# A change to a kernel

A Trainium2 kernel in raw Bass. Each change is traced through the code before it is run; then its result is given, and at the end why.

## The inputs

The reference program's inputs, by name, type and shape:

~~~text
x: float32 [4, 128, 512]
ctx_512: float32 [4, 2048, 256]
L0_xattn_Wq: float32 [512, 512]
L0_xattn_bq: float32 [512]
L0_xattn_Wk: float32 [256, 512]
L0_xattn_bk: float32 [512]
L0_xattn_Wv: float32 [256, 512]
L0_xattn_bv: float32 [512]
L0_attn_D: float32 [512]
L0_attn_Lambda_re: float32 [64]
L0_attn_Lambda_im: float32 [64]
L0_attn_log_dt: float32 [512]
L0_attn_W_re: float32 [512, 64]
L0_attn_W_im: float32 [512, 64]
L0_ffn_w_gate: float32 [512, 8]
L0_ffn_b_gate: float32 [8]
L0_ffn_W1: float32 [8, 512, 2048]
L0_ffn_b1: float32 [8, 2048]
L0_ffn_W2: float32 [8, 2048, 512]
L0_ffn_b2: float32 [8, 512]
~~~

## The kernel

This version passes the check below. Parts that the changes do not touch are left out, as marked.

~~~python
from contextlib import ExitStack
import concourse.bass as bass
from concourse import mybir
F32 = mybir.dt.float32
F32R = mybir.dt.float32r
I32 = mybir.dt.int32
U32 = mybir.dt.uint32
ALU = mybir.AluOpType
ACT = mybir.ActivationFunctionType
AX = mybir.AxisListType.X
P = 128
NB, LQ, D = 4, 128, 512
LK, DC = 2048, 256
NS = 64
NE, DM = 8, 2048
DCH, CCH, MCH = D // P, DC // P, DM // P
# ... lines 17 to 19 left out
AH, BL = 16, 8
HG = P // AH
MAXW = NE + (NB * LQ - NE) // P
HB_CH = 4
NB2 = 2
NSLOT = 8
# ... lines 26 to 32 stand in the diff
ROUND = 1.5 * 2.0 ** 23
TWO_PI = 6.283185307179586
# ... lines 35 to 46 stand in the diff
H_BANK, T_BANK, Y_BANK = (4, 5), (6, 7), 0
FILLS = [(S_BANK[d], ("wqk", d)) for d in range(DCH)]
FILLS += [((T0, T1, T2, O_BANK)[b], ("xnT", b)) for b in range(NB)]
FILLS += [(S_BANK[c], ("q", c)) for c in range(CCH)] + [(O_BANK, ("qb", 0))]
# ... lines 51 to 60 left out
FILLS += [(T1, ("uc", 0)), (T2, ("us", 0)), (T0, ("k2",)), (S_BANK[2], ("uc", 1)), (S_BANK[3], ("us", 1)),
# ... lines 62 to 64 left out
          (T1, ("lg", 2)), (T2, ("x2T", 3)), (T2, ("lg", 3)), (S_BANK[0], ("route",))]
FILLS += [(S_BANK[c], ("xs", c)) for c in range(DCH)]
FILL_NO = {}
FILL_COUNT = [0] * 8
for _bank, _what in FILLS:
    FILL_COUNT[_bank] += 1
    FILL_NO[_what] = (_bank, FILL_COUNT[_bank])
# ... lines 72 to 79 stand in the diff
        def sem(name):
            return stack.enter_context(nc.semaphore(name))
        bank = stack.enter_context(nc.psum_tensor("bank", [P, 8, 512], F32))
        def next_at():
# ... lines 84 to 90 stand in the diff
        hbuf = sb("hbuf", [P, 1024])
        late = sb("late", [P, 5 * D])
        kfreq = late[:, 0:2 * D].rearrange("p (k h) -> p k h", k=2)
        wri = late[:, 2 * D:4 * D].rearrange("p (k h) -> p k h", k=2)
        dt_sb = late[:, 4 * D:5 * D]
        xs_t = late[:].rearrange("p (c n) -> p c n", c=DCH)
        small = sb("small", [P, 1024])
        tab = sb("tab", [P, TABLE_COLS])
        cols = sb("cols", [P, COLS])
        icols = sb("icols", [P, 24], I32)
        def table(name):
            lo, hi = TABLES[name]
            return tab[:, lo:hi]
        ident, ones = table("ident"), table("ones")
# ... lines 105 to 108 left out
        b_tab = ring[:, 7, :].rearrange("p (b h) -> p b h", h=D)
        b_sin1 = ring[:, 6, :].rearrange("p (b h) -> p b h", h=D)
        k_parts = ring[:, 6, :].rearrange("p (b h) -> p b h", h=D)
        b_sin2 = work[:].rearrange("p (b h) -> p b h", h=D)
        xn2 = work[:, 0:2048].rearrange("p (b h) -> p b h", h=D)
        scratch = ring[:, 8:10, :].rearrange("p s n -> p (s n)")
        xn1 = scratch[:, 0:2048].rearrange("p (b h) -> p b h", h=D)
# ... lines 116 to 119 left out
        u_sb = scratch[:, 4096:6144].rearrange("p (b h) -> p b h", h=D)
# ... lines 121 to 124 left out
        def by_heads(v):
            return v.rearrange("p a h -> p (a h)").rearrange("p (g n) -> p g n", n=4 * HG)
        a_mags = [by_heads(v) for v in (u_sb, b_tab[:, 0:4, :], b_tab[:, 4:8, :], b_tab[:, 0:4, :])]
        def heads(v):
            return v.rearrange("p (g h) -> p g h", h=HG)
        def steps_of(first, last):
            return slice(HG * first, HG * last)
        wk_at = 4 * D - DCH * (DC + 1)
        wk_sb = late[:, wk_at:4 * D].rearrange("p (e c) -> p e c", e=DCH)
        spectra = [[half[:, i * D:(i + 1) * D] for i in range(4)] for half in (work[:, 2048:4096], probs)]
        bv_sb = scratch[0:1, 7168 + 2 * DC:8192]
        xn2_t = wri[:, 1, :].rearrange("p (c n) -> p c n", c=DCH)
# ... lines 137 to 149 stand in the diff
        x_lo = nc.alloc_sbuf_tensor_at("x_lo", [P, DCH, P], F32R, offset=work_at + 3584 * 4)
        h_hi = nc.alloc_sbuf_tensor_at("h_hi", [P, 2, HB_CH, P], F32R, offset=hbuf_at)
        h_lo = nc.alloc_sbuf_tensor_at("h_lo", [P, 2, HB_CH, P], F32R, offset=work_at + 1024 * 4)
        xn2_hi = [w_hi[:, 2 + b // 2, b % 2, :] for b in range(NB)]
        xn2_lo = [w_lo[:, 2 + b // 2, b % 2, :] for b in range(NB)]
        onehot = nc.alloc_sbuf_tensor_at("onehot", [P, NB, D], F32R, offset=work_at)
        _next = [0]
        def col(n):
            _next[0] += n
            assert _next[0] <= COLS
# ... lines 160 to 166 stand in the diff
        bkq_prod, bkq_sum = col(DCH), col(1)
        qbias, wqb, q_bk = col(3), col(DCH), col(NB)
        row_stats, nbias = col(2 * NB * NQ), col(NB)
        qmax, rsum = row_stats[:, 0:NB * NQ], row_stats[:, NB * NQ:]
        rmax, rmax_q, rtot = col(1), col(1), col(1)
        quarter = col(1)
        spare = row_stats
        logits = tab[:, TABLES["pick"][0]:TABLES["pick"][0] + NB * NE].rearrange("p (b e) -> p b e", e=NE)
        rt0 = TABLES["cos_f"][0]
        def route(i, n):
            return tab[:, rt0 + i:rt0 + i + n]
        lmax = route(0, 4)
        lsub = route(4, 32).rearrange("p (b e) -> p b e", e=NE)
        first = route(36, 32).rearrange("p (b e) -> p b e", e=NE)
# ... lines 181 to 187 stand in the diff
        cum9 = tab[:, rt1 + 40:rt1 + 49]
        slot_e = tab[:, rt1 + 57:rt1 + 89].rearrange("p (b e) -> p b e", e=NE)
        slot = tab[:, rt1 + 89:rt1 + 93]
        rt2 = TABLES["cos_t"][0]
# ... lines 192 to 198 left out
        row_i = icols[:, 17:21].bitcast(U32)
        wg_sb = sb("wg_sb", [P, DCH, NE])
        bg_sb = sb("bg_sb", [P, NE])
        d_sb = kfreq[0:1, 1, :]
        filled = [sem(f"bank{k}_filled") for k in range(8)]
        drained = [sem(f"bank{k}_drained") for k in range(8)]
        place_loaded = [sem(f"place{k}_loaded") for k in range(NSLOT)]
        params_loaded, tab_loaded, x_loaded = sem("params_loaded"), sem("tab_loaded"), sem("x_loaded")
        bkq_loaded = sem("bkq_loaded")
        qk_loaded, bv_loaded, wri_loaded = sem("qk_loaded"), sem("bv_loaded"), sem("wri_loaded")
        wv_loaded, gate_loaded, d_loaded = sem("wv_loaded"), sem("gate_loaded"), sem("d_loaded")
        bias_loaded = sem("bias_loaded")
        b2_loaded = [sem(f"b2_{i}_loaded") for i in range(NB2)]
        dve_step = sem("dve_step")
        dt_ready, step_mag_ready, step_ph_ready = sem("dt_ready"), sem("step_mag_ready"), sem("step_ph_ready")
        half_ready, zeros_ready = sem("half_ready"), sem("zeros_ready")
        a_mags_ready, b_mags_ready, a_mags_used = sem("a_mags_ready"), sem("b_mags_ready"), sem("a_mags_used")
        coarse_start = sem("coarse_start")
        a_phase_ready, b_phase_ready = sem("a_phase_ready"), sem("b_phase_ready")
        b_turned_ready = sem("b_turned_ready")
        turns_ready = sem("turns_ready")
        a_sin_ready, b_sin_ready = sem("a_sin_ready"), sem("b_sin_ready")
        b_tab_ready = sem("b_tab_ready")
        var_ready, rstd_ready = sem("var_ready"), sem("rstd_ready")
        xn1_ready, bkq_ready, rmax_ready = sem("xn1_ready"), sem("bkq_ready"), sem("rmax_ready")
        u_ready, xn2_ready = sem("u_ready"), sem("xn2_ready")
        xn2_hi_ready, xn2_lo_ready = sem("xn2_hi_ready"), sem("xn2_lo_ready")
        hot_ready, lsub_ready, lexp_ready = sem("hot_ready"), sem("lsub_ready"), sem("lexp_ready")
        windows_ready, rows_ready = sem("windows_ready"), sem("rows_ready")
        onehot_ready, pad_ready = sem("onehot_ready"), sem("pad_ready")
        x_hi_ready, xw_ready = sem("x_hi_ready"), sem("xw_ready")
        parts_used = sem("parts_used")
        hi_ready, lo_ready = sem("hi_ready"), sem("lo_ready")
        h_copied = [sem(f"h{p}_copied") for p in range(2)]
        t_filled = [sem(f"t{p}_filled") for p in range(2)]
        h_relu = [sem(f"h{p}_relu") for p in range(2)]
# ... lines 235 to 242 stand in the diff
            return j // NSLOT + (3 if weight_place(j) < NB else 1)
        def after_fill(eng, what):
            b, n = FILL_NO[what]
            eng.wait_ge(filled[b], n)
        def after_read(eng, what):
            b, n = FILL_NO[what]
            eng.wait_ge(drained[b], n)
        def may_fill(eng, what):
            b, n = FILL_NO[what]
            if n > 1:
                eng.wait_ge(drained[b], n - 1)
            return bank[:, b, :]
        def did_fill(ins, what):
            ins.then_inc(filled[FILL_NO[what][0]], 1)
        def may_read(eng, what):
            after_fill(eng, what)
            return bank[:, FILL_NO[what][0], :]
        def did_read(ins, what):
            ins.then_inc(drained[FILL_NO[what][0]], 1)
        def sorted_tokens(eng, c, copy):
            src = may_read(eng, ("xs", c))
# ... lines 264 to 267 left out
        def unit_of(e, n):
            what, i = BLOCKS[n // 2]
            return UNITS * e + (0 if what == "h" else 2) + i // 2
        def weight_part(e, n):
            what, i = BLOCKS[n // 2]
# ... lines 273 to 279 left out
        def wait_block(eng, w, what, i):
            back = i < 0
            n = 2 * BLOCKS.index((what, i % 4)) + 2
            eng.wait_ge(parts_used, PARTS * w + n + (0 if back else PARTS))
        def halved(n):
# ... lines 285 to 292 stand in the diff
        @block.sync
        def _(sp):
# ... lines 295 to 301 stand in the diff
                    .then_inc(place_loaded[2 * (b % 2)], 16)
            def load_context(b):
                sp.dma_start(ring[:, 2 * (b % 2) + 1, :], ctx[b].rearrange("(p k) c -> p (k c)", p=P)) \
                    .then_inc(place_loaded[2 * (b % 2) + 1], 16)
            load_turned(0)
            load_context(0)
            sp.dma_start(wv_sb, wv.rearrange("(c p) n -> p c n", p=P)).then_inc(wv_loaded, 16)
            load_turned(1)
            load_context(1)
            after_fill(sp, ("wqk", DCH - 1))
            sp.dma_start(wri, w_ri.rearrange("k n h -> n k h")).then_inc(wri_loaded, 16)
            sp.dma_start(d_sb, d_skip).then_inc(d_loaded, 16)
            after_fill(sp, ("q", CCH - 1))
            sp.dma_start(bv_sb, bv.rearrange("(o d) -> o d", o=1)).then_inc(bv_loaded, 16)
            after_fill(sp, ("s", 0, NQ - 1))
            load_turned(2)
            after_fill(sp, ("s", 1, NQ - 1))
            load_turned(3)
            after_fill(sp, ("pv", 0))
            load_context(2)
            after_fill(sp, ("pv", 1))
            load_context(3)
            def load_unit(j):
# ... lines 325 to 332 left out
                sp.dma_start(dst, src).then_inc(place_loaded[weight_place(j)], 16)
            for j in range(NSLOT):
                after_fill(sp, (("s", 2, NQ - 1), ("s", 3, NQ - 1), ("pv", 2), ("pv", 3), ("k1", K1 - 1), ("k1", K1 - 1),
                                ("k1", K1 - 1), ("k2",))[j])
                load_unit(j)
            sp.wait_ge(windows_ready, 1)
            last = [sp.value_load(win_i[0:1, e + 1:e + 2], min_val=0, max_val=MAXW) for e in range(NE)]
            def load_b2(e):
                sp.dma_start(b2_sb[e % NB2], b2[e].partition_broadcast(P)).then_inc(b2_loaded[e % NB2], 16)
            def next_b2(e):
                sp.wait_ge(y_added, last[e] + 1)
                sp.wait_ge(b2_loaded[e % NB2], 16 * (e // NB2 + 1))
                load_b2(e + NB2)
            after_fill(sp, ("xs", DCH - 1))
            for e in range(NB2):
                load_b2(e)
            for j in range(NSLOT, NE * UNITS):
                e, u = divmod(j - NSLOT, UNITS)
                if u == 0 and e > 0:
                    next_b2(e - 1)
                block = BLOCKS.index(("h" if u < 2 else "o", 2 * (u % 2) + 1))
                sp.wait_ge(parts_used, PARTS * last[e] + 2 * block + 2)
                sp.wait_ge(place_loaded[weight_place(j)], 16 * (weight_count(j) - 1))
# ... lines 356 to 365 stand in the diff
            act.dma_start(times_c, times).then_inc(params_loaded, 16)
            act.dma_start(bkq_sb, bkq.rearrange("(e p) k -> p e k", p=P)).then_inc(bkq_loaded, 16)
            act.dma_start(wg_sb[:], w_gate.rearrange("(c p) e -> p c e", p=P)).then_inc(gate_loaded, 16)
            act.dma_start(bg_sb[:], b_gate.partition_broadcast(P)).then_inc(gate_loaded, 16)
# ... lines 370 to 374 left out
            def turns(first, last):
                for i in range(first, last):
                    if i < AH:
                        dst, shift = a_tab[:, :, steps_of(i, i + 1)], phase_c[:, 0:1]
                    else:
                        dst, shift = heads(b_sin1[:, i - AH, :]), phase_c[:, 1:2]
                    ins = act.activation(dst, heads(dt_sb), ACT.Identity, scale=step_ph[:, i:i + 1], bias=shift)
                    if i % 2:
                        ins.then_inc(turns_ready, 1)
            def a_sines(i):
                act.wait_ge(a_phase_ready, 2 * i + 2)
                sines = a_tab[:, :, steps_of(max(4 * i, 1), 4 * i + 4)]
                act.activation(sines, sines, ACT.Sin, scale=-TWO_PI).then_inc(a_sin_ready, 1)
            def b_sines(i):
                act.wait_ge(b_turned_ready, 2 * i + 2)
                sines = b_sin1[:, max(4 * i, 1):4 * i + 4, :]
                act.activation(sines, sines, ACT.Sin, scale=-TWO_PI).then_inc(b_sin_ready, 1)
                act.wait_ge(half_ready, 2)
                sines = b_sin2[:, max(4 * i, 1):4 * i + 4, :]
                act.activation(sines, sines, ACT.Sin, scale=-TWO_PI, bias=quarter).then_inc(b_sin_ready, 1)
            def weights_copy(d):
                src = may_read(act, ("wqk", d))
                act.activation(wqk[:, d, :], src[:, 0:DC], ACT.Identity)
                if d == DCH - 1:
                    act.activation(qbias, src[:, DC + 4:DC + 7], ACT.Identity)
                did_read(act.activation(wqb[:, d:d + 1], src[:, DC:DC + 1], ACT.Identity), ("wqk", d))
            def turned_rows(b):
                src = may_read(act, ("xnT", b))
                did_read(act.activation(xn1_t[:, :, b * P:(b + 1) * P], src.rearrange("p (c n) -> p c n", c=DCH),
                                        ACT.Identity), ("xnT", b))
            turns(1, AH)
# ... lines 406 to 412 left out
            did_read(act.activation(q_t[:, 0, :], src, ACT.Identity, bias=qbias[:, 0:1]), ("q", 0))
            turns(AH + 1, AH + BL // 2)
            a_sines(1)
            a_sines(2)
            turns(AH + BL // 2, AH + BL)
# ... lines 418 to 427 left out
            def turned_gate_rows(b):
# ... lines 429 to 431 left out
                did_read(act.activation(xn2_t, src.rearrange("p (c n) -> p c n", c=DCH), ACT.Identity), ("x2T", b))
            def a_magnitudes(first, last):
                act.wait_ge(step_mag_ready, 1)
                for step in range(first, last):
# ... lines 436 to 439 left out
                    ins = act.activation(a_mags[i][:, :, steps_of(k, k + 1)], heads(dt_sb), ACT.Exp,
                                         scale=step_mag[:, step:step + 1])
                    if step % 4 == 3:
                        ins.then_inc(a_mags_ready, 1)
            def b_magnitudes(first, last):
                act.wait_ge(a_mags_used, 3 if first >= 4 else 4)
                for k in range(first, last):
                    if k == 0:
                        act.wait_ge(wri_loaded, 16)
                        act.activation(b_tab[0:NS, 0, :], wri[0:NS, 0, :], ACT.Identity)
                        ins = act.activation(b_tab[NS:P, 0, :], wri[NS:P, 1, :], ACT.Identity, scale=-1.0)
                    else:
                        ins = act.activation(b_tab[:, k, :], dt_sb, ACT.Exp, scale=step_mag[:, AH + k:AH + k + 1])
                    if k % 4 == 3:
                        ins.then_inc(b_mags_ready, 1)
            def turned_probs(b, j):
# ... lines 456 to 458 left out
                did_read(act.activation(probs_t[:, KPQ * j:KPQ * j + KPQ, :],
                                        src.rearrange("p (k n) -> p k n", k=KPQ), ACT.Identity),
# ... lines 461 to 506 left out
            did_read(act.activation(kfreq[:, 1, :], src, ACT.Identity), ("k3", 1))
            def rows_high(b):
                act.wait_ge(xn2_ready, b + 1)
                act.activation(xn2_hi[b], xn2[:, b, :], ACT.Identity).then_inc(xn2_hi_ready, 1)
# ... lines 511 to 519 left out
            for c in range(0, DCH, 2):
                sorted_tokens(act, c, lambda dst, src: act.activation(dst, src, ACT.Identity))
            def split_high(e, w, n):
                unit = unit_of(e, n)
                act.wait_ge(place_loaded[weight_place(unit)], 16 * weight_count(unit))
                act.wait_ge(parts_used, PARTS * (w + 1) + n - NSPLIT + 1)
                if n == 2:
                    after_fill(act, ("xs", DCH - 1))
                act.activation(w_hi[:, n % NSPLIT, :, :], weight_part(e, n), ACT.Identity).then_inc(hi_ready, 1)
# ... lines 529 to 535 stand in the diff
            def block_relu(e, w, k):
                block_may_relu(act, 0, w, k)
                for i in range(HB_CH):
                    m = 2 * HB_CH * k + i
                    ins = act.activation(hid[0][:, i * P:(i + 1) * P], bank[:, T_BANK[0], i * P:(i + 1) * P], ACT.Relu,
                                         bias=b1_sb[:, e, m:m + 1])
                ins.then_inc(h_relu[0], 1)
# ... lines 543 to 549 stand in the diff
            act.wait_ge(rows_sent, 32)
            for e in range(NE):
                with act.If(bounds[e] < bounds[e + 1]):
                    with act.Fori(bounds[e], bounds[e + 1]) as w:
                        for n in range(4):
                            split_high(e, w, n)
                        outputs_copy(w)
                        for n in range(4, 6):
                            split_high(e, w, n)
                        block_copy(w, 0)
                        for n in (7,):
                            split_high(e, w, n)
                        block_relu(e, w, 0)
                        block_high(w, 0)
                        for n in range(8, 10):
                            split_high(e, w, n)
                        block_high(w, 1)
# ... lines 567 to 577 stand in the diff
            steps = [0]
            def link(ins):
                steps[0] += 1
                ins.then_inc(dve_step, 1)
                dve.wait_ge(dve_step, steps[0])
            dve.memset(m_half, -0.5).then_inc(half_ready, 1)
            dve.memset(quarter, TWO_PI / 4).then_inc(half_ready, 1)
            dve.wait_ge(dt_ready, 2)
            dve.tensor_scalar(step_mag, step_l, decay, -1.0, ALU.mult, ALU.mult).then_inc(step_mag_ready, 1)
            dve.tensor_scalar(step_ph, step_l, lam_c[:, 1:2], 1.0 / TWO_PI, ALU.mult, ALU.mult) \
                .then_inc(step_ph_ready, 1)
            def phases(turns, whole, n, ready):
                dve.wait_ge(turns_ready, n)
                if n > 1:
                    dve.wait_ge(*((a_phase_ready, n - 1) if n <= AH // 2 + 1 else (b_phase_ready, n - AH // 2 - 1)))
                link(dve.tensor_scalar(whole, turns, ROUND, ROUND, ALU.add, ALU.subtract))
# ... lines 594 to 597 left out
            def b_phases(i):
                first, last = max(2 * i, 1), 2 * i + 2
                phases(b_sin1[:, first:last, :], round_v[:, 0:last - first, :], AH // 2 + i + 1, b_phase_ready)
            def b_turned(i):
                dve.wait_ge(b_phase_ready, i + 1)
                dve.wait_ge(rows_sent, 32)
                here = b_sin1[:, max(2 * i, 1):2 * i + 2, :]
                dve.scalar_tensor_tensor(out=b_sin2[:, max(2 * i, 1):2 * i + 2, :], in0=here, scalar=-0.25, in1=here,
                                         op0=ALU.is_lt, op1=ALU.add).then_inc(b_turned_ready, 1)
            norms = [0]
            def norm_stats(tiles):
                first = max(norms[0] - 1, 0) % NB
                norms[0] += 1
                for i, t in enumerate(tiles, first):
                    link(dve.bn_stats(bn6, x_sb[:, t, :]))
                    link(dve.bn_aggr(mv[:, 2 * i:2 * i + 2], bn6))
                var = mv.rearrange("p (t k) -> p t k", k=2)[:, first:first + len(tiles), 1:2]
                dve.tensor_scalar(var_eps[:, first:first + len(tiles)].unsqueeze(2), var, EPS, None, ALU.add) \
                    .then_inc(var_ready, 1)
                return norms[0], first
            def normalized(which, tiles, dst, ready):
                number, first = which
                dve.wait_ge(rstd_ready, number)
                for i, t in enumerate(tiles):
                    k = first + i
                    ins = dve.tensor_scalar(dst[i], x_sb[:, t, :], mv[:, 2 * k:2 * k + 1], rstd[:, k:k + 1],
                                            ALU.subtract, ALU.mult)
# ... lines 625 to 627 left out
            dve.wait_ge(x_loaded, 16)
            which = norm_stats(range(NB))
            dve.wait_ge(bkq_loaded, 16)
            link(dve.tensor_tensor(bkq_prod, bkq_sb[:, :, 0], bkq_sb[:, :, 1], ALU.mult))
            dve.tensor_reduce(bkq_sum, bkq_prod, AX, ALU.add).then_inc(bkq_ready, 1)
# ... lines 633 to 643 left out
            did_read(dve.tensor_scalar(q_t[:, 1, :], src, qbias[:, 1:2], None, ALU.add), ("q", 1))
# ... lines 645 to 648 left out
            did_read(dve.tensor_scalar(q_bk[:, 0:1], src[:, 0:1], qbias[:, 2:3], None, ALU.add), ("qb", 0))
# ... lines 650 to 652 left out
            def row_bias(b):
                link(dve.tensor_reduce(rmax, qmax[:, NQ * b:NQ * b + NQ], AX, ALU.max))
                link(dve.tensor_tensor(rmax_q, rmax, q_bk[:, b:b + 1], ALU.add))
                dve.tensor_tensor(nbias[:, b:b + 1], q_bk[:, b:b + 1], rmax_q, ALU.subtract).then_inc(rmax_ready, 1)
            def a_table(i):
# ... lines 658 to 660 left out
                rows = a_tab[:, :, steps_of(4 * i + first, 4 * i + 4)]
                dve.tensor_tensor(rows, rows, a_mags[i][:, :, steps_of(first, 4)], ALU.mult).then_inc(a_mags_used, 1)
            def fine(i):
                return slice(max(4 * i, 1), 4 * i + 4)
            def b_weighted(i, k):
# ... lines 666 to 668 left out
                return dve.tensor_tensor(sines, sines, wri[:, k, :].unsqueeze(1).to_broadcast([P, sines.shape[1], D]),
                                         ALU.mult)
            def b_sum(i):
                rows = fine(i)
                return dve.tensor_tensor(b_sin1[:, rows, :], b_sin1[:, rows, :], b_sin2[:, rows, :], ALU.add)
            def b_table(i):
                rows = fine(i)
                dve.wait_ge(b_mags_ready, 2 - i)
                dve.tensor_tensor(b_tab[:, rows, :], b_tab[:, rows, :], b_sin1[:, rows, :], ALU.mult) \
                    .then_inc(b_tab_ready, 1)
            def kernel_part(f):
                own = table("own").unsqueeze(1).unsqueeze(1).to_broadcast([P, 4, BL, HG])
                src = may_read(dve, ("k1", f)).rearrange("p (g b two h) -> p g b two h", g=4, b=BL, two=2)
# ... lines 682 to 684 left out
                dst = k_parts.rearrange("p b (g two h) -> p g b two h", two=2, h=HG)[:, g:g + 4, :, two, :]
                did_read(dve.tensor_tensor(dst, src[:, :, :, two, :], own, ALU.mult), ("k1", f))
# ... lines 687 to 692 left out
            def attention_out(b):
                src = may_read(dve, ("pv", b))
                link(dve.tensor_reduce(rtot, rsum[:, NQ * b:NQ * b + NQ], AX, ALU.add))
                link(dve.reciprocal(rtot, rtot))
# ... lines 697 to 747 left out
            link(ins)
# ... lines 749 to 761 left out
            link(ins)
# ... lines 763 to 767 left out
            link(b_weighted(0, 1))
# ... lines 769 to 776 left out
            link(ins)
# ... lines 778 to 780 left out
            link(b_weighted(1, 1))
            attention_out(2)
            link(b_sum(1))
# ... lines 784 to 812 left out
            def rows_low(b):
                dve.wait_ge(xn2_hi_ready, b + 1)
                dve.wait_ge(xn2_ready, b + 1)
                dve.tensor_tensor(xn2_lo[b], xn2[:, b, :], xn2_hi[b], ALU.subtract).then_inc(xn2_lo_ready, 1)
# ... lines 817 to 829 left out
            link(dve.tensor_reduce(lmax, logits, AX, ALU.max))
            link(dve.tensor_tensor(first, logits, per_e(lmax), ALU.is_equal))
            link(dve.tensor_tensor(first, first, table("rank_e").unsqueeze(1).to_broadcast([P, NB, NE]), ALU.mult))
            link(dve.tensor_reduce(fmax, first, AX, ALU.max))
            dve.tensor_tensor(hot, first, per_e(fmax), ALU.is_equal).then_inc(hot_ready, 1)
            dve.tensor_tensor(lsub, logits, per_e(lmax), ALU.subtract).then_inc(lsub_ready, 1)
            link(dve.memset(seq_before[:, 0, :], 0.0))
            src = may_read(dve, ("route",))
            ranks = src[:, 0:NB * NE].rearrange("p (b e) -> p b e", e=NE)
            seq_counts = src[:, NB * NE:2 * NB * NE].rearrange("p (b e) -> p b e", e=NE)
            for b in range(NB):
                link(dve.tensor_tensor(seq_before[:, b + 1, :], seq_before[:, b, :], seq_counts[:, b, :], ALU.add))
            counts = seq_before[:, NB, :]
            did_read(dve.tensor_tensor(slot_e, seq_before[:, 0:NB, :], ranks, ALU.add), ("route",))
            before = table("before_e").rearrange("p (e f) -> p e f", f=NE)
            link(dve.tensor_tensor(cum_prod, before, counts.unsqueeze(1).to_broadcast([P, NE + 1, NE]), ALU.mult))
            link(dve.tensor_reduce(off9, cum_prod, AX, ALU.add))
            dve.tensor_scalar(nwin, counts, P / 2 - 0.5, 1.0 / P, ALU.add, ALU.mult)
            after_read(dve, ("route",))
            link(dve.tensor_tensor(slot_e, slot_e, off9[:, 0:NE].unsqueeze(1).to_broadcast([P, NB, NE]), ALU.add))
            link(dve.tensor_tensor(slot_e, slot_e, hot, ALU.mult))
            link(dve.tensor_reduce(slot, slot_e, AX, ALU.add))
            link(dve.tensor_tensor(slot_k, slot.unsqueeze(2).to_broadcast([P, NB, NB]),
                                   table("blocks").unsqueeze(1).to_broadcast([P, NB, NB]), ALU.subtract))
            for b in range(NB):
                dve.tensor_tensor(onehot[:, b, :].rearrange("p (k s) -> p k s", k=NB),
                                  table("iota").unsqueeze(1).to_broadcast([P, NB, P]),
                                  slot_k[:, b, :].unsqueeze(2).to_broadcast([P, NB, P]), ALU.is_equal) \
                    .then_inc(onehot_ready, 1)
            link(dve.tensor_scalar(nwin, nwin, ROUND, None, ALU.add))
            link(dve.tensor_scalar(nwin, nwin, ROUND, None, ALU.subtract))
            link(dve.tensor_tensor(cum_prod, before, nwin.unsqueeze(1).to_broadcast([P, NE + 1, NE]), ALU.mult))
            link(dve.tensor_reduce(cum9, cum_prod, AX, ALU.add))
# ... lines 863 to 874 stand in the diff
            bounds.append(dve.value_load(win_i[0:1, 1:2], min_val=0, max_val=MAXW))
            offset = dve.value_load(off_i[0:1, 0:1], min_val=0, max_val=NB * P)
            for c in range(1, DCH, 2):
                sorted_tokens(dve, c, dve.tensor_copy)
# ... lines 879 to 882 left out
            def block_copy(w, k):
                block_may_copy(dve, 1, w, k)
                dve.tensor_copy(hid[1], bank[:, H_BANK[1], :]).then_inc(h_copied[1], 1)
            def block_relu(e, w, k):
                block_may_relu(dve, 1, w, k)
                for i in range(HB_CH):
                    m = HB_CH * (2 * k + 1) + i
                    ins = dve.tensor_scalar(hid[1][:, i * P:(i + 1) * P], bank[:, T_BANK[1], i * P:(i + 1) * P],
                                            b1_sb[:, e, m:m + 1], 0.0, ALU.add, ALU.max)
# ... lines 892 to 904 stand in the diff
                    offset = dve.value_load(off_i[0:1, e:e + 1], min_val=0, max_val=NB * P)
                with dve.If(bounds[e] < bounds[e + 1]):
                    with dve.Fori(bounds[e], bounds[e + 1]) as w:
                        x_win = xs_t[:, :, bass.ds(window_row(offset, w - bounds[e]), P)]
# ... lines 909 to 911 left out
                        for n in (0, 1, 2, 3, 4, 5, 7):
                            low_part(e, w, n)
                        block_copy(w, 0)
                        block_low(w, 0)
                        block_relu(e, w, 0)
                        for n in range(8, 10):
                            low_part(e, w, n)
                        block_low(w, 1)
# ... lines 920 to 933 stand in the diff
                tiles = slice(0, NB) if k == 1 else slice((k - 2) % NB, (k - 2) % NB + 1)
# ... lines 935 to 945 stand in the diff
            pool.wait_ge(half_ready, 1)
            for k in range(2 * NB + 1):
                inverse_root(k + 1)
# ... lines 949 to 970 stand in the diff
                return slice(c * P, (c + 1) * P)
            pe.wait_ge(qk_loaded, 32)
            for d in range(DCH):
# ... lines 974 to 1026 left out
            def probs_context(b, quarters=range(NQ)):
                for j in quarters:
# ... lines 1029 to 1031 left out
                    dst = bank[:, O_BANK, 0:DC]
# ... lines 1033 to 1037 left out
            def kernel_products(f):
                dst = may_fill(pe, ("k1", f))
                for i in range(4):
                    wide = 4 * (f % (K1 // 2)) + i
                    ins = pe.matmul(dst[:, i * P:(i + 1) * P], a_tab[:, 2 * wide + f // (K1 // 2), :],
                                    b_tab[:, :, 2 * HG * wide:2 * HG * (wide + 1)], start=True, stop=True)
                did_fill(ins, ("k1", f))
            def kernel_in_time():
# ... lines 1046 to 1050 left out
                pick = table("pick")
                for i in range(BL):
                    ins = pe.matmul(dst, pick[:, BL - 1 - i:BL - 1 - i + P], k_parts[:, i, :],
                                    start=False, stop=i == BL - 1)
                did_fill(ins, ("k2",))
            def kernel_in_frequency():
                after_read(pe, ("k2",))
                for i in range(2):
                    dst = may_fill(pe, ("k3", i))
                    did_fill(pe.matmul(dst, table(("cos_f", "sin_f")[i]), k_time, start=True, stop=True), ("k3", i))
# ... lines 1061 to 1075 left out
            def to_frequency(b):
                pe.wait_ge(u_ready, b + 1)
                for what, name in ((("uc", b), "cos_f"), (("us", b), "sin_f")):
                    dst = may_fill(pe, what)
                    did_fill(pe.matmul(dst, table(name), u_sb[:, b, :], start=True, stop=True), what)
            def to_time(b):
# ... lines 1082 to 1085 left out
                pe.matmul(dst, table("cos_t"), cos1, start=True, stop=False)
                pe.matmul(dst, table("cos_t"), cos2, start=False, stop=False)
                pe.matmul(dst, table("sin_t"), sin1, start=False, stop=False)
                did_fill(pe.matmul(dst, table("sin_t"), sin2, start=False, stop=True), ("y", b))
            def turn_gate_rows(b):
                pe.wait_ge(xn2_ready, b + 1)
                dst = may_fill(pe, ("x2T", b))
                for c in range(DCH):
                    ins = pe.transpose(dst[:, col_slice(c)], xn2[:, b, col_slice(c)], ident)
# ... lines 1095 to 1151 left out
            dst = may_fill(pe, ("route",))
            pe.wait_ge(hot_ready, 1)
            pe.matmul(dst[:, 0:NB * NE], table("earlier"), hot_2d, start=True, stop=True)
            ins = pe.matmul(dst[:, NB * NE:2 * NB * NE], ones, hot_2d, start=True, stop=True)
            did_fill(ins, ("route",))
# ... lines 1157 to 1164 left out
            def products(e, w, what, i, dst, rows, start, stop):
                for g in range(2):
                    n = 2 * BLOCKS.index((what, i)) + g
                    if n in WHOLE:
# ... lines 1169 to 1171 left out
                    else:
                        pe.wait_ge(lo_ready, HALVED * w + halved(n))
                        terms = [(rows(x, 2 * g + c), part[:, n % NSPLIT, c, :])
# ... lines 1175 to 1179 left out
            def hidden(e, w, i):
                p, k = i % 2, i // 2
                pe.wait_ge(h_copied[p], 2 * w + k + 1)
                products(e, w, "h", i, bank[:, H_BANK[p], :], lambda x, d: (x_hi, x_lo)[x][:, d, :], True, True)
            def turn_hidden(w, i):
                p, k = i % 2, i // 2
                pe.wait_ge(h_copied[p], 2 * w + k + 2)
                pe.wait_ge(h_relu[p], 2 * w + k + 1)
                for c in range(HB_CH):
                    ins = pe.transpose(bank[:, T_BANK[p], col_slice(c)], hid[p][:, col_slice(c)], ident)
# ... lines 1190 to 1196 stand in the diff
            for b in range(8):
                pe.wait_ge(drained[b], FILL_COUNT[b])
            for e in range(NE):
                with pe.If(bounds[e] < bounds[e + 1]):
                    with pe.Fori(bounds[e], bounds[e + 1]) as w:
# ... lines 1202 to 1207 left out
                        pe.wait_ge(y_copied, w + 1)
# ... lines 1209 to 1215 left out
def shape_tables():
    import numpy as np
    t = np.zeros((P, TABLE_COLS), np.float32)
    def put(name, value):
        lo, hi = TABLES[name]
        t[:, lo:hi] = value
    p = np.arange(P)
    angle = np.pi * (((2 * p[None, :] + 1) * p[:, None]) % (4 * P)) / (2 * P)
    put("ident", np.eye(P))
    put("ones", 1.0)
    put("cos_f", np.cos(angle))
    put("sin_f", np.sin(angle))
    put("cos_t", np.cos(angle.T) / P)
    put("sin_t", np.sin(angle.T) / P)
    put("pick", np.arange(P + BL - 1)[None, :] == (BL * (p // HG) + BL - 1)[:, None])
    put("own", np.arange(HG)[None, :] == (p % HG)[:, None])
# ... lines 1232 to 1237 stand in the diff
def time_tables():
    import numpy as np
    p = np.arange(P)
    times = np.tile(np.concatenate([BL * np.arange(AH), np.arange(BL)]), (P, 1))
    turns = np.where(p[:, None] < NS, [[0.25, 0.25, 0.5]], [[0.0, 0.5, 0.75]])
    return np.concatenate([times, turns], 1).astype(np.float32)
def kernel(**inputs):
    import numpy as np
    import concourse.bacc as bacc
    from concourse.bass_utils import run_bass_kernel_spmd
    g = {k: np.asarray(v) for k, v in inputs.items()}
    nc = bacc.Bacc("TRN2", target_bir_lowering=False, num_devices=1)
    w_re_t, w_im_t = g["L0_attn_W_re"].T, g["L0_attn_W_im"].T
    lam = np.stack([g["L0_attn_Lambda_re"], g["L0_attn_Lambda_im"]], 1)
    arrays = {
        "x": g["x"].reshape(NB * LQ, D),
# ... lines 1254 to 1256 left out
        "wkb_t": np.concatenate([g["L0_xattn_Wk"].T, g["L0_xattn_bk"][:, None]], 1),
        "bkq": np.stack([g["L0_xattn_bk"], g["L0_xattn_bq"]], 1),
# ... lines 1259 to 1261 left out
        "w_ri": np.stack([np.concatenate([w_re_t, w_re_t]), np.concatenate([w_im_t, w_im_t])]),
        "lam": np.concatenate([lam, lam]),
        "d_skip": g["L0_attn_D"].reshape(1, D),
# ... lines 1265 to 1273 left out
    arrays = {f"in_{k}": np.ascontiguousarray(v) for k, v in arrays.items()}
    args = [nc.dram_tensor(k, v.shape, mybir.dt.from_np(v.dtype), kind="ExternalInput").ap()
            for k, v in arrays.items()]
    out = nc.dram_tensor("out", (NB * LQ, D), F32, kind="ExternalOutput").ap()
    perceiver_layer(nc, *args, out)
    r = run_bass_kernel_spmd(nc, [arrays], core_ids=[0])
    return r.results[0]["out"].reshape(NB, LQ, D)
~~~

## The check

Each version is built for the chip and then run in the instruction-level simulator with its race detector on. The run must end, and the outputs must be finite and agree with the reference within bounds. A version can fail by a data race, a semaphore race, a deadlock, NaN or inf, wrong values, a read of memory that it has not written, or a refusal by the build. The simulator fills memory that was never written with NaN and refuses most reads of bytes that still belong to an earlier tile.

## Change 1, to the kernel above

~~~diff
--- before.py
+++ after.py
@@ -26,7 +26,7 @@
 NSPLIT = 4
 BLOCKS = (("h", 0), ("h", 1), ("h", 2), ("o", 0), ("h", 3), ("o", 1), ("o", 2), ("o", 3))
 PARTS = 2 * len(BLOCKS)
-WHOLE = (6, 12, 13, 15)
+WHOLE = (6, 14, 15)
 HALVED = PARTS - len(WHOLE)
 UNITS = 4
 EPS = 1e-5
@@ -35,12 +35,12 @@
 TABLES = {}
 _at = 0
 for _name, _n in (("ident", P), ("ones", P), ("cos_f", P), ("sin_f", P), ("cos_t", P), ("sin_t", P),
-                  ("pick", P + BL - 1), ("own", HG), ("earlier", P), ("iota", P), ("blocks", NB), ("rank_e", NE),
+                  ("pick", P + BL - 1), ("own", HG), ("token", NB), ("earlier", P), ("iota", P), ("blocks", NB), ("rank_e", NE),
                   ("before_e", (NE + 1) * NE)):
     TABLES[_name] = (_at, _at + _n)
     _at += _n
 TABLE_COLS = _at
-COLS = 172
+COLS = 148
 K1 = 16
 S_BANK = [0, 1, 2, 3]
 T0, T1, T2, O_BANK = 4, 5, 6, 7
@@ -72,8 +72,7 @@
 def perceiver_layer(nc, x, ctx, ctx_turned, wq_t, wkb_t, bkq, wv, bv, log_dt, w_ri, lam, d_skip,
                     w_gate, b_gate, w1, b1, w2, b2, times, tables, out):
     x_rows = x.rearrange("(b t) h -> t b h", t=P)
-    out_rows = out.rearrange("(b t) h -> t b h", t=P)
-    y_rows = nc.dram_tensor("y_rows", ((NB + 1) * P, D), F32, kind="Internal").ap()
+    sorted_rows = nc.dram_tensor("sorted_rows", ((NB + 1) * P, D + 2), F32, kind="Internal").ap()
     with ExitStack() as stack:
         def sb(name, shape, dt=F32):
             return stack.enter_context(nc.sbuf_tensor(name, shape, dt))
@@ -84,7 +83,9 @@
             return -(-nc.sbuf_base // 32) * 32
         ring_at = next_at()
         ring = sb("ring", [P, NSLOT + 2, 4096])
-        x_sb = sb("x_sb", [P, NB, D])
+        x_ext = sb("x_ext", [P, NB, D + 2])
+        x_sb = x_ext[:, :, 0:D]
+        x_rows_w = x_ext[:, 0, :]
         work_at = next_at()
         work = sb("work", [P, 4096])
         hbuf_at = next_at()
@@ -137,13 +138,12 @@
         wv_sb = hbuf[:].rearrange("p (c n) -> p c n", c=CCH)
         round_v = small[:].rearrange("p (a h) -> p a h", h=D)
         by_group = small[:].rearrange("p (g n) -> p g n", n=2 * HG)
-        zeros = work[:, 0:D]
+        pad_rows = work[:, 0:D + 2]
         k_time = small[:, 0:D]
         b1_sb = small[:, 0:NE * MCH].rearrange("p (e c) -> p e c", e=NE)
         y_out = small[:, 512:1024]
         b2_sb = [work[:, i * D:(i + 1) * D] for i in range(NB2)]
         hid = [work[:, 2048 + i * D:2560 + i * D] for i in range(2)]
-        y_tok = xn2
         w_hi = nc.alloc_sbuf_tensor_at("w_hi", [P, NSPLIT, 2, 512], F32R, offset=ring_at + NSLOT * 16384)
         w_lo = nc.alloc_sbuf_tensor_at("w_lo", [P, NSPLIT, 2, 512], F32R, offset=ring_at + (NSLOT + 1) * 16384)
         x_hi = nc.alloc_sbuf_tensor_at("x_hi", [P, DCH, P], F32R, offset=work_at + 3072 * 4)
@@ -160,7 +160,7 @@
             return cols[:, _next[0] - n:_next[0]]
         lam_c, decay, times_c = col(2), col(1), col(AH + BL + 3)
         step_l, phase_c = times_c[:, 0:AH + BL], times_c[:, AH + BL:]
-        step_mag, step_ph = col(AH + BL), col(AH + BL)
+        step_mag, step_ph = col(AH + BL), step_l
         bn6, mv = col(6), col(2 * NB)
         rstd, var_eps, m_half = col(NB), col(NB), col(NB)
         bkq_sb = col(2 * DCH).rearrange("p (e k) -> p e k", k=2)
@@ -181,7 +181,9 @@
         hot_2d = route(68, 32)
         hot = hot_2d.rearrange("p (b e) -> p b e", e=NE)
         fmax = route(100, 4)
-        psum_e, prob = route(104, 4), route(108, 4)
+        psum_e = route(104, 4)
+        prob = x_ext[:, :, D:D + 1].rearrange("p b o -> p (b o)")
+        token = x_ext[:, :, D + 1:D + 2].rearrange("p b o -> p (b o)").bitcast(U32)
         rt1 = TABLES["sin_f"][0]
         lexp = tab[:, rt1:rt1 + 32].rearrange("p (b e) -> p b e", e=NE)
         nwin = tab[:, rt1 + 32:rt1 + 40]
@@ -235,8 +237,8 @@
         h_hi_ready = [sem(f"h{p}_hi_ready") for p in range(2)]
         h_lo_ready = [sem(f"h{p}_lo_ready") for p in range(2)]
         y_copied, y_added, rows_sent = sem("y_copied"), sem("y_added"), sem("rows_sent")
-        gathered = [sem(f"gathered{b}") for b in range(NB)]
-        result_ready, result_sent = sem("result_ready"), sem("result_sent")
+        sorted_sent, prob_ready = sem("sorted_sent"), sem("prob_ready")
+        x_rows_loaded, x_rows_ready = sem("x_rows_loaded"), sem("x_rows_ready")
         def weight_place(j):
             return (0, 2, 1, 3, 4, 5, 7, 6)[j % NSLOT]
         def weight_count(j):
@@ -285,8 +287,11 @@
             return n + 1 - len([m for m in WHOLE if m <= n])
         def block_may_copy(eng, p, w, k):
             wait_block(eng, w, "h", 2 * k + p)
-            eng.wait_ge(h_lo_ready[p], 2 * w + k + 1)
-            wait_block(eng, w, "o", 2 * k + p - 2)
+            if p == 0 or k == 1:
+                eng.wait_ge(h_lo_ready[p], 2 * w + k + 1 if p == 0 else w + 2)
+            before = 2 * k + p - 2
+            if not {2 * BLOCKS.index(("o", before % 4)) + g for g in range(2)}.isdisjoint(WHOLE):
+                wait_block(eng, w, "o", before)
         def block_may_relu(eng, p, w, k):
             eng.wait_ge(t_filled[p], 2 * w + k + 2)
         block = stack.enter_context(nc.Block())
@@ -295,7 +300,7 @@
             sp.dma_start(dt_sb, log_dt.partition_broadcast(P)).then_inc(params_loaded, 16)
             sp.dma_start(wk_sb, wkb_t.rearrange("(e p) c -> p e c", p=P)).then_inc(qk_loaded, 16)
             sp.dma_start(wq_sb, wq_t.rearrange("(e p) d -> p e d", p=P)).then_inc(qk_loaded, 16)
-            sp.dma_start(x_sb[:], x_rows).then_inc(x_loaded, 16)
+            sp.dma_start(x_sb, x_rows).then_inc(x_loaded, 16)
             sp.dma_start(tab[:], tables).then_inc(tab_loaded, 16)
             def load_turned(b):
                 sp.dma_start(ctx_t[b], ctx_turned[b].rearrange("(c p) n -> p c n", p=P)) \
@@ -356,10 +361,6 @@
                 load_unit(j)
             for e in range((NE * UNITS - NSLOT) // UNITS - 1, NE - NB2):
                 next_b2(e)
-            for b in range(NB):
-                sp.wait_ge(result_ready, b + 1)
-                sp.dma_start(out_rows[:, b, :], x_sb[:, b, :]).then_inc(result_sent, 16)
-            sp.wait_ge(result_sent, 16 * NB)
         @block.scalar
         def _(act):
             act.dma_start(lam_c, lam).then_inc(params_loaded, 16)
@@ -529,7 +530,9 @@
             def outputs_copy(w):
                 act.wait_ge(parts_used, PARTS * w + PARTS)
                 act.wait_ge(rows_sent, 16 * w + 16)
-                act.activation(y_out, bank[:, Y_BANK, :], ACT.Identity).then_inc(y_copied, 1)
+                act.wait_ge(sorted_sent, 16 * NB)
+                act.wait_ge(x_rows_ready, w + 1)
+                act.activation(y_out, bank[:, Y_BANK, :], ACT.Identity, scale=x_rows_w[:, D:D + 1]).then_inc(y_copied, 1)
             def block_copy(w, k):
                 block_may_copy(act, 0, w, k)
                 act.activation(hid[0], bank[:, H_BANK[0], :], ACT.Identity).then_inc(h_copied[0], 1)
@@ -543,7 +546,7 @@
             def block_high(w, i):
                 p, k = i % 2, i // 2
                 act.wait_ge(h_relu[p], 2 * w + k + 2)
-                wait_block(act, w, "o", i - 2)
+                wait_block(act, w, "o", i - 2 if p == 0 else i - 4)
                 act.activation(h_hi[:, p, :, :], hid[p].rearrange("p (m s) -> p m s", m=HB_CH), ACT.Identity) \
                     .then_inc(h_hi_ready[p], 1)
             act.wait_ge(bias_loaded, 16)
@@ -567,11 +570,10 @@
                         for n in range(10, 12):
                             split_high(e, w, n)
                         block_copy(w, 1)
+                        for n in range(12, 14):
+                            split_high(e, w, n)
                         block_relu(e, w, 1)
                         block_high(w, 2)
-                        for n in (14,):
-                            split_high(e, w, n)
-                        block_high(w, 3)
             outputs_copy(bounds[NE])
         @block.vector
         def _(dve):
@@ -863,12 +865,13 @@
             dve.tensor_copy(win_i, cum9).then_inc(windows_ready, 1)
             dve.tensor_copy(off_i, off9[:, 0:NE]).then_inc(windows_ready, 1)
             dve.tensor_copy(row_i, slot).then_inc(rows_ready, 1)
-            one_ahead = [*h_copied, *t_filled, *h_relu, *h_lo_ready, y_added]
+            dve.tensor_copy(token, table("token")).then_inc(rows_ready, 1)
+            one_ahead = [*h_copied, *t_filled, *h_relu, *h_lo_ready, y_added, x_rows_ready]
             for i, s in enumerate(one_ahead + PARTS * [parts_used]):
                 dve.memset(spare[:, i:i + 1], 0.0).then_inc(s, 1)
             dve.wait_ge(lexp_ready, 1)
             link(dve.tensor_reduce(psum_e, lexp, AX, ALU.add))
-            link(dve.reciprocal(prob, psum_e))
+            dve.reciprocal(prob, psum_e).then_inc(prob_ready, 1)
             dve.memset(xs_t[:, :, NB * P:], 0.0).then_inc(pad_ready, 1)
             dve.wait_ge(windows_ready, 2)
             bounds = [dve.value_load(win_i[0:1, 0:1], min_val=0, max_val=MAXW)]
@@ -892,13 +895,18 @@
                 ins.then_inc(h_relu[1], 1)
             def block_low(w, i):
                 p, k = i % 2, i // 2
-                dve.wait_ge(h_hi_ready[p], 2 * w + k + 1)
+                dve.wait_ge(h_hi_ready[p], 2 * w + k + 1 if p == 0 else w + 1)
                 dve.tensor_tensor(h_lo[:, p, :, :], hid[p].rearrange("p (m s) -> p m s", m=HB_CH), h_hi[:, p, :, :],
                                   ALU.subtract).then_inc(h_lo_ready[p], 1)
             def low_part(e, w, n):
                 dve.wait_ge(hi_ready, HALVED * w + halved(n))
                 dve.tensor_tensor(w_lo[:, n % NSPLIT, :, :], weight_part(e, n), w_hi[:, n % NSPLIT, :, :],
                                   ALU.subtract).then_inc(lo_ready, 1)
+            def bias_added(e, w):
+                dve.wait_ge(x_rows_loaded, 16 * w + 16)
+                dve.wait_ge(b2_loaded[e % NB2], 16 * (e // NB2 + 1))
+                dve.scalar_tensor_tensor(out=x_rows_w[:, 0:D], in0=b2_sb[e % NB2], scalar=x_rows_w[:, D:D + 1],
+                                         in1=x_rows_w[:, 0:D], op0=ALU.mult, op1=ALU.add).then_inc(x_rows_ready, 1)
             for e in range(NE):
                 if e > 0:
                     bounds.append(dve.value_load(win_i[0:1, e + 1:e + 2], min_val=0, max_val=MAXW))
@@ -920,14 +928,11 @@
                         for n in range(10, 12):
                             low_part(e, w, n)
                         block_copy(w, 1)
+                        for n in range(12, 14):
+                            low_part(e, w, n)
                         block_low(w, 2)
                         block_relu(e, w, 1)
-                        low_part(e, w, 14)
-                        block_low(w, 3)
-            for b in range(NB):
-                dve.wait_ge(gathered[b], 16)
-                dve.scalar_tensor_tensor(out=x_sb[:, b, :], in0=y_tok[:, b, :], scalar=prob[:, b:b + 1],
-                                         in1=x_sb[:, b, :], op0=ALU.mult, op1=ALU.add).then_inc(result_ready, 1)
+                        bias_added(e, w)
         @block.gpsimd
         def _(pool):
             def inverse_root(k):
@@ -935,11 +940,12 @@
                 pool.wait_ge(var_ready, k)
                 pool.tensor_tensor(rstd[:, tiles], var_eps[:, tiles], m_half[:, tiles], ALU.pow) \
                     .then_inc(rstd_ready, 1)
-            pool.memset(zeros, 0.0).then_inc(zeros_ready, 1)
-            pool.wait_ge(zeros_ready, 1)
+            pool.memset(pad_rows[:, 0:D + 1], 0.0).then_inc(zeros_ready, 1)
+            pool.memset(pad_rows[:, D + 1:D + 2], 1.0).then_inc(zeros_ready, 1)
+            pool.wait_ge(zeros_ready, 2)
             for i in range(2):
                 rows = slice(i * P // 2, (i + 1) * P // 2)
-                pool.dma_start(y_rows[NB * P:, :][rows], zeros[rows]).then_inc(rows_sent, 16)
+                pool.dma_start(sorted_rows[NB * P:, :][rows], pad_rows[rows]).then_inc(rows_sent, 16)
             pool.memset(a_tab[0:NS, :, steps_of(0, 1)], 1.0).then_inc(coarse_start, 1)
             pool.memset(a_tab[NS:P, :, steps_of(0, 1)], 0.0).then_inc(coarse_start, 1)
             pool.wait_ge(coarse_start, 2)
@@ -949,22 +955,28 @@
             pool.wait_ge(windows_ready, 2)
             bounds = [pool.value_load(win_i[0:1, e:e + 1], min_val=0, max_val=MAXW) for e in range(NE + 1)]
             offsets = [pool.value_load(off_i[0:1, e:e + 1], min_val=0, max_val=NB * P) for e in range(NE)]
+            pool.wait_ge(rows_ready, 2)
+            pool.wait_ge(prob_ready, 1)
+            for b in range(NB):
+                pool.indirect_dma_start(sorted_rows, bass.IndirectOffsetOnAxis(ap=row_i[:, b:b + 1], axis=0),
+                                        x_ext[:, b, :], None).then_inc(sorted_sent, 16)
+            pool.wait_ge(sorted_sent, 16 * NB)
             for e in range(NE):
-                pool.wait_ge(b2_loaded[e % NB2], 16 * (e // NB2 + 1))
                 with pool.If(bounds[e] < bounds[e + 1]):
                     with pool.Fori(bounds[e], bounds[e + 1]) as w:
                         first_row = window_row(offsets[e], w - bounds[e])
+                        pool.wait_ge(y_copied, w + 1)
+                        pool.wait_ge(rows_sent, 16 * w + 32)
+                        pool.dma_start(x_rows_w, sorted_rows[bass.ds(first_row, P), :]).then_inc(x_rows_loaded, 16)
+                        pool.wait_ge(x_rows_ready, w + 2)
                         pool.wait_ge(y_copied, w + 2)
-                        pool.tensor_tensor(y_out, y_out, b2_sb[e % NB2], ALU.add).then_inc(y_added, 1)
+                        pool.tensor_tensor(y_out, y_out, x_rows_w[:, 0:D], ALU.add).then_inc(y_added, 1)
                         pool.wait_ge(y_added, w + 2)
-                        pool.dma_start(y_rows[bass.ds(first_row, P), :], y_out).then_inc(rows_sent, 16)
+                        pool.tensor_tensor(rstd, m_half, m_half, ALU.mult)
+                        pool.indirect_dma_start(out, bass.IndirectOffsetOnAxis(ap=x_rows_w[:, D + 1:D + 2].bitcast(U32), axis=0),
+                                                y_out, None, bounds_check=NB * LQ - 1, oob_is_err=False) \
+                            .then_inc(rows_sent, 16)
             pool.wait_ge(rows_sent, 16 * bounds[NE] + 32)
-            pool.tensor_tensor(rstd, m_half, m_half, ALU.mult)
-            pool.wait_ge(rows_ready, 1)
-            for b in range(NB):
-                pool.indirect_dma_start(y_tok[:, b, :], None, y_rows,
-                                        bass.IndirectOffsetOnAxis(ap=row_i[:, b:b + 1], axis=0)) \
-                    .then_inc(gathered[b], 16)
         @block.tensor
         def _(pe):
             def col_slice(c):
@@ -1190,7 +1202,10 @@
                 ins.then_inc(t_filled[p], 1)
             def output(e, w, i):
                 p, k = i % 2, i // 2
-                pe.wait_ge(h_lo_ready[p], 2 * w + k + 2)
+                if i == 3:
+                    pe.wait_ge(h_relu[p], 2 * w + k + 2)
+                else:
+                    pe.wait_ge(h_lo_ready[p], 2 * w + k + 2 if p == 0 else w + 2)
                 products(e, w, "o", i, bank[:, Y_BANK, :], lambda x, c: (h_hi, h_lo)[x][:, p, c, :], i == 0, i == 3)
             pe.wait_ge(windows_ready, 2)
             bounds = [pe.value_load(win_i[0:1, e:e + 1], min_val=0, max_val=MAXW) for e in range(NE + 1)]
@@ -1232,6 +1247,7 @@
     put("earlier", p[:, None] < p[None, :])
     put("iota", np.arange(P))
     put("blocks", P * np.arange(NB))
+    put("token", P * np.arange(NB)[None, :] + p[:, None])
     put("rank_e", NE - np.arange(NE))
     put("before_e", (np.arange(NE)[None, :] < np.arange(NE + 1)[:, None]).ravel())
     return t
~~~

### Trace

1. Hunks in order.
- `WHOLE` becomes (6, 14, 15), so `HALVED` is 13.
- Table "token" adds 4 columns. `COLS` falls to 148.
- DRAM `y_rows` becomes `sorted_rows` [640, 514]. `x_ext` [P, 4, 514] holds `x_sb`, and `x_rows_w` is its block 0.
- `zeros` becomes `pad_rows` (514 columns of `work`). `y_tok` goes.
- `step_ph` aliases `step_l`. `prob` and `token` move to columns 512 and 513 of `x_ext`.
- Semaphores `gathered`, `result_*` give way to `sorted_sent`, `prob_ready`, `x_rows_loaded`, `x_rows_ready`.
- `block_may_copy`, `block_high`, `block_low` and `output` get new counts. ACT and DVE loops split parts 12, 13 and drop `block_high/low(w, 3)`.
- SP loses the result DMAs. ACT scales by prob, DVE adds `bias_added`, and Pool sorts rows, loads them, adds and scatters to `out`.

2. Part counts. BLOCKS give h0 0-1, h1 2-3, h2 4-5, o0 6-7, h3 8-9, o1 10-11, o2 12-13, o3 14-15. ACT splits 0-5, 7, 8-13, which is 13 parts. DVE's list is the same 13. `halved(13)` = 14-1 = 13, and `halved(7)` = 7. PE therefore waits for exactly the part's own low half.

3. Are slots of `w_hi` reused early? n=12 takes slot 0, last used by 8, and waits 16(w+1)+9, which covers parts 0..8. n=13 waits +10, covering part 9. In the next window n=0 waits 16(w+1)-3 in that window's numbering, so the old part 12 is used; n=1 covers 13. DVE's `w_lo` follows `hi_ready`, which follows the same wait.

4. `h_lo_ready[1]` starts at 1 and gains one per window. After `block_low(w,1)` it is w+2: 2, 3, 4 for w=0, 1, 2. `output` i=1 asks w+2. `h_hi_ready[1]` starts at 0, is w+1 after `block_high(w,1)`, and `block_low` asks w+1. For p=0 there are still two each, so the old formulas hold.

5. Who frees `hid[1]`? At k=0 the previous content was o3's, read by PE for the whole parts. `before` = -1, -1 % 4 = 3, and {14,15} meets `WHOLE`, so the wait is 16w+16. That is all parts of window w-1, and at w=0 it is met by the 16 memset increments. At k=1 the content was block 1's, read by ACT and DVE for hi/lo; `w + 2` closes it, and o1 has no whole part. For p=0, k=1, part 6 is whole, so `wait_block` asks 16w+24, after o0. For p=0, k=0, o2 is halved and 2w+1 covers `block_low(w-1,2)`.

6. `h_hi[1]` is next written at `block_high(w,1)` with i-4 = -3, o1, threshold 16w+12: o1 of window w-1 is done. `block_high(w,2)` waits for o0, at 16w+24. Both cover the last reader.

7. o3 waits `h_relu[1]` >= 2w+3. The start is 1, plus two per window, so `block_relu(w,1)` makes 2w+3. The operands for whole parts are in lines 1169-1171, left out; the wait on the relu matches a direct read of `hid`.

8. Can the new order stall? ACT now splits 12, 13 before `block_relu(w,1)`, needing parts 8 and 9, which is h3. h3 needs `h_copied[1]` >= 2w+2, from DVE's `block_copy(w,0)`, and low parts 8, 9. All come earlier on both engines. DVE's copy of h3 comes before its low parts 12, 13, and h3 does not need them. `block_low(w,2)` needs `block_high(w,2)`, which needs the turned h2. PE lines 1202-1207 are left out, but neither h3 nor o1 depends on parts 12 or 13, so no printed cycle appears.

9. Window handshake. `x_rows_ready` starts at 1 through `one_ahead`, now 10 entries; 26 columns of `spare`, which has 2·NB·NQ = 32 with NQ = 4.
- w=0: ACT waits `sorted_sent` 64 and `x_rows_ready` 1, reads prob in `x_rows_w`, and `y_copied`=1. Pool then sees `y_copied` 1, `rows_sent` 32, and loads. DVE's `bias_added` waits 16 and makes `x_rows_ready` 2.
- w=1: ACT asks parts 32 and `x_rows_ready` 2, scales window 0's output, `y_copied`=2. Pool, waiting for `x_rows_ready` 2 and `y_copied` 2, adds, makes `y_added` 2, and sends (`rows_sent` 48). Pool's next load waits for 48 and `y_copied` 2.
- Last, w=N-1: the final `outputs_copy(bounds[NE])` makes `y_copied` N+1, which Pool asks. The end wait 16N+32 matches.

10. Is `x_rows_w` overwritten under a reader? Readers are ACT's scale (`y_copied` >= w+1), DVE (`x_rows_ready`, already awaited), Pool's add (`y_added`), and the scatter's indices (`rows_sent` >= 16w+32). At w=0 the sort DMAs are closed by `sorted_sent` 64. `y_out` before ACT's write of w>=2 needs 16w+16, the send of window w-2.

11. b2. Its reader moved to DVE. SP's `next_b2` waits `y_added` >= last+1, and Pool adds only after `x_rows_ready`, so the slot was read. Could DVE wait for a b2 that SP cannot load? b2[e] needs windows through expert e-2 added. That needs `outputs_copy` of the following window, which sits near that window's start, before DVE reaches `bias_added`, even if expert e-1 is empty. No cycle.

12. First writers. Prob: `reciprocal` then `prob_ready`. Token: `tensor_copy` from the table into a U32 view, `rows_ready` 2. Pool waits for both. x_ext columns 0..511 come from x and its updates. Rows 512..639 of `sorted_rows` come from `pad_rows`, awaited by `rows_sent` 32. Their token bits are 0x3F800000, far above 511, so `oob_is_err=False` drops them.

13. Does the scatter yield the right values? A last window of expert e may spill into later experts' rows and write wrong values to `out`. Their own windows run later and each send is awaited, so the final write is right. The Trainium skill's DMA page requires unique indices within one scatter; slots and tokens are unique. The value is prob·y + (prob·b2 + x), the old formula.

14. `pad_rows` spills two columns into `b_sin2` row 1. DVE's `b_turned` has `dve.wait_ge(rows_sent, 32)` before writing there, and ACT's sine follows `b_turned_ready`.

15. `step_ph` in place. `step_mag` reads `step_l` first, then the second instruction reads and overwrites it. This is a write after read on DVE, not a read after write, and no wait stands between the two instructions. `turns` uses `step_ph`, the new value. The column saving is exactly 24.

16. Operands. The Pool add uses SBUF only. ACT reads PSUM with an SBUF [P,1] scale. DVE's inputs both start at partition 0. `"p b o -> p (b o)"` merges a size-one dim at stride 514, which is expressible as one step. Space: +8, +4, -24 columns; `x_ext` is 8224 bytes, a multiple of 32. The repeated write to `rstd` has no remaining reader.

17. Nothing found fails. The riskiest access is the reload of `x_rows_w` while scale and scatter indices may still be read, closed by `pool.wait_ge(y_copied, w + 1)` and `pool.wait_ge(rows_sent, 16 * w + 32)`. Residual doubt lies in the left-out PE order and the strided views. The forecast is a pass.

Verdict before the run: it passes the check (chance of passing: 77 in 100).

### Result

The version passed the check. It also gave the right result on a Trainium2 chip.

## Why change 1 passed

A near version failed with a data race:

~~~text
RaceCondition: Single-core race (core 0)
READ(x_ext) without proper synchronization with prior op WRITE(x_ext) that updates x_rows_loaded to 16, but this READ only waited on x_rows_loaded >= 0. The prior op is SDMA packets on SWDGE queue 0 (qPoolDynamic) engines 0,1,2,3,4,5,6,7,8,9,10,11,12,13,14,15 (#6 on engine 0).
Prior Instruction I-3565 :  PL DMACopy out=[dt.float32@x_ext_set:[[2056, 128], [1, 514]], R64[Pool_bcreg0_lo:Pool_bcreg0_hi]] in=[dt.float32@sorted_rows_set:R[Pool_tmp_3563][[514, 128], [1, 514]], R64[Pool_bcreg0_lo:Pool_bcreg0_hi]] queue=qPoolDynamic mode=Copy oob_is_err=True cce_op=AluOpType.bypass single_packet=False ant_dge_precooked=False  update:S[x_rows_loaded]+=16
[cut]
~~~

From that version to this one:

~~~diff
--- before.py
+++ after.py
@@ -532,4 +532,5 @@
                 act.wait_ge(rows_sent, 16 * w + 16)
                 act.wait_ge(sorted_sent, 16 * NB)
+                act.wait_ge(x_rows_ready, w + 1)
                 act.activation(y_out, bank[:, Y_BANK, :], ACT.Identity, scale=x_rows_w[:, D:D + 1]).then_inc(y_copied, 1)
             def block_copy(w, k):
@@ -866,5 +867,5 @@
             dve.tensor_copy(row_i, slot).then_inc(rows_ready, 1)
             dve.tensor_copy(token, table("token")).then_inc(rows_ready, 1)
-            one_ahead = [*h_copied, *t_filled, *h_relu, *h_lo_ready, y_added]
+            one_ahead = [*h_copied, *t_filled, *h_relu, *h_lo_ready, y_added, x_rows_ready]
             for i, s in enumerate(one_ahead + PARTS * [parts_used]):
                 dve.memset(spare[:, i:i + 1], 0.0).then_inc(s, 1)
@@ -968,5 +969,5 @@
                         pool.wait_ge(rows_sent, 16 * w + 32)
                         pool.dma_start(x_rows_w, sorted_rows[bass.ds(first_row, P), :]).then_inc(x_rows_loaded, 16)
-                        pool.wait_ge(x_rows_ready, w + 1)
+                        pool.wait_ge(x_rows_ready, w + 2)
                         pool.wait_ge(y_copied, w + 2)
                         pool.tensor_tensor(y_out, y_out, x_rows_w[:, 0:D], ALU.add).then_inc(y_added, 1)
~~~

The delicate access is ACT's `scale=x_rows_w[:, D:D + 1]`. At trip w it needs the rows loaded for window w-1. In the near version ACT waited for `parts_used`, `rows_sent` and `sorted_sent`. At w=1 those ask 32, 32 and 64, and none of them needs Pool's first row load to have landed. The message reports this gap: a READ of `x_ext` against I-3565, the Pool copy that updates `x_rows_loaded` to 16, with the read waiting only for 0. The reader is cut off. By elimination it is ACT's activation: DVE waits for `x_rows_loaded` itself, Pool waits for DVE, and the one wait that the repair adds is ACT's.

`act.wait_ge(x_rows_ready, w + 1)` closes the gap. `one_ahead` seeds the semaphore to 1, so w=0 passes. It reaches 2 only after `bias_added`, which waits `x_rows_loaded` 16, and w=1 asks 2. Pool's wait moves from `w + 1` to `w + 2` to count the seed. Without the seed, ACT's first trip would wait for DVE, DVE for the load, and the load for `y_copied` 1: a deadlock (not run).

The rule comes from the message: a wait chain reaching the full count of the DMA that wrote the bytes orders a read after it. The DMA page agrees that only the full 16 means landed.

The trace in hindsight. The forecast was right. Step 9 decided it: "ACT asks parts 32 and `x_rows_ready` 2" is the order that the near version lacked. Step 17 then named the opposite hazard, the reload under a reader, and never asked what orders ACT's read after the load. Step 13 is false in "slots and tokens are unique": every pad row carries 0x3F800000, so a window reaching row 512 can repeat it; step 12's bounds check drops those rows. The other counts recompute: 13 halved parts, 26 spare columns used, `rows_sent` 48, 8224 bytes. NQ = 4 in step 9 is a guess from unprinted lines; steps 7 and 8 rest partly on left-out PE lines. Step 15 does not say what orders its write after read on DVE. The result settles the strided views and the absence of a stall.

To carry over. When a loop's consumer starts reading a buffer that a DMA refills each trip, check both directions: the refill after the last read, and the read after that refill's full count, directly or through a chain. Where a one-ahead seed is added to a semaphore, recount every wait on it.
